# A change to a kernel

A Trainium2 kernel in raw Bass. Each change is traced through the code before it is run; then its result is given, and at the end why.

## The inputs

The reference program's inputs, by name, type and shape:

~~~text
x: float32 [32, 112, 512]
ctx_2048: float32 [32, 375, 512]
mask_Bx1xSxS2_ff0: float32 [32, 1, 112, 375]
L0_xattn_Wq: float32 [512, 512]
L0_xattn_bq: float32 [512]
L0_xattn_Wk: float32 [512, 128]
L0_xattn_bk: float32 [128]
L0_xattn_Wv: float32 [512, 128]
L0_xattn_bv: float32 [128]
L0_xattn_Wo: float32 [512, 512]
L0_xattn_bo: float32 [512]
L0_xattn_gamma: float32 [512]
L0_xattn_beta: float32 [512]
L1_xattn_Wq: float32 [512, 512]
L1_xattn_bq: float32 [512]
L1_xattn_Wk: float32 [512, 128]
L1_xattn_bk: float32 [128]
L1_xattn_Wv: float32 [512, 128]
L1_xattn_bv: float32 [128]
L1_xattn_Wo: float32 [512, 512]
L1_xattn_bo: float32 [512]
L1_xattn_gamma: float32 [512]
L1_xattn_beta: float32 [512]
~~~

## The kernel

This version passes the check below. Parts that the changes do not touch are left out, as marked.

~~~python
import concourse.bass as bass
from concourse import mybir
from contextlib import ExitStack
F32 = mybir.dt.float32
BF16 = mybir.dt.bfloat16
U32 = mybir.dt.uint32
I32 = mybir.dt.int32
ALU = mybir.AluOpType
ACT = mybir.ActivationFunctionType
AX_X = mybir.AxisListType.X
B, S, S2, D = 32, 112, 375, 512
NH, NKV, HD = 32, 8, 16
NG = NH // NKV
LAYERS = 2
PAR = 2
P = 128
DC = D // P
KC = 3
KCS = S2 // KC
GL = NG * S
SCALE = float(HD) ** -0.5
EPS = 1e-6
LOWEST = -3.0e38
UNITS = LAYERS * B // PAR
PER = B // PAR
TERMS = [(0, 0), (0, 1), (1, 0), (1, 1), (0, 2), (2, 0)]
NT = len(TERMS)
KT = NT * HD
PARTS = 3
KM = KT + PARTS
MLOADS = 4
MROW = B * S * S2 // (MLOADS * KCS)
BLOADS = 4
BROW = B * S * S2 // (BLOADS * P)
assert MROW * MLOADS * KCS == B * S * S2 == BROW * BLOADS * P
# ... lines 36 to 46 stand in the diff
    post = i - 1 + p
    proj = i + 1
    stored = i - 1
    return main, ahead, post, proj, stored
def exists(p, i):
    return tuple(0 <= n < UNITS for n in units(p, i))
def layers(p, i):
    return tuple(0 if n < PER else 1 for n in units(p, i))
def starts_layer(p, i):
    return isinstance(i, int) and (p, i) == (0, PER - 1)
def first_values(p, i):
    return isinstance(i, int) and (p, i) == (1, -1)
def first_outputs(p, i):
    return isinstance(i, int) and (p, i) == (1, 0)
def need(eng, sem, value):
    if isinstance(value, int) and value <= 0:
        return
    eng.wait_ge(sem, value)
# ... lines 65 to 67 left out
def cross_attention_two_layers(nc, xT_d, x_d, ctxT_d, mask_d, mflat_d, W, out):
    y_d = nc.dram_tensor("y_mid", (B, S, D), F32, kind="Internal").ap()
    yT_d = nc.dram_tensor("yT_mid", (B, P, DC * S), F32, kind="Internal").ap()
    mbits_d = mflat_d.rearrange("n p m -> (n p m)").rearrange("(n p m) -> n p m", n=BLOADS, p=P)
    with ExitStack() as ctx:
        def sb(name, shape, dt=F32):
            return ctx.enter_context(nc.sbuf_tensor(name, shape, dt))
        def ps(name, shape, dt=F32):
            return ctx.enter_context(nc.psum_tensor(name, shape, dt))
        def sem(name):
            return ctx.enter_context(nc.semaphore(name))
        def two(make, name, *a):
            return [make(f"{name}{n}", *a) for n in range(2)]
        wq = two(sb, "wq", [P, DC, NG, P])
        wk = two(sb, "wk", [P, DC, P])
        wv = two(sb, "wv", [P, DC, P])
        wo = two(sb, "wo", [P, NG, D])
        bq = two(sb, "bq", [P, NG])
        bqs = two(sb, "bqs", [P, NG])
        bk = two(sb, "bk", [P, 1])
        bv = two(sb, "bv", [KCS, P])
        bo = two(sb, "bo", [S, D])
        gamma = two(sb, "gamma", [S, D])
        beta = two(sb, "beta", [S, D])
        ident = sb("ident", [P, P])
        ident4 = sb("ident4", [S, NG, S])
        negident = sb("negident", [S, S], BF16)
        neghalf = sb("neghalf", [S, 1])
        zero = sb("zero", [S, 1])
        pause = sb("pause", [S, 1])
        warm = sb("warm", [1, 1])
        mcols = sb("mcols", [P, BLOADS])
        mcol = sb("mcol", [P, 1])
# ... lines 101 to 110 stand in the diff
        kr = sb("kr", [P, S2])
        kp = two(sb, "kp", [P, PARTS, S2], BF16)
        qs = two(sb, "qs", [P, NKV, GL], BF16)
        ks = two(sb, "ks", [P, NKV, S2], BF16)
        vs = two(sb, "vs", [KCS, KC, NKV, HD, 2])
        scratch = sb("scratch", [S, 2, S2])
# ... lines 117 to 121 left out
        probs = sb("probs", [P, PIECES, 2, GL])
        mbits = probs[:, :, :, :].rearrange("p a b c -> p (a b c)").bitcast(U32)
        oraw = [sb(f"oraw{h}", [P, GL]) for h in range(2)]
        oc = sb("oc", [P, GL])
        osum = sb("osum", [P, GL])
        orec = sb("orec", [P, GL])
        on = sb("on", [P, GL])
        res = sb("res", [S, D])
# ... lines 130 to 132 left out
        veps = sb("veps", [S, 1])
        rstd = sb("rstd", [S, 1])
        zg = sb("zg", [S, D])
        y = two(sb, "y", [S, D])
        yT = sb("yT", [P, DC, S])
        sc = [ps(f"sc{h}", [P, 512]) for h in range(2)]
        ms = [ps(f"ms{h}", [P, 2, 512]) for h in range(2)]
        pv = ps("pv", [P, 512])
        job = ps("job", [P, 512])
# ... lines 142 to 150 left out
        flag_col = sem("flag_col")
        flag_row = sem("flag_row")
        flag_ok = sem("flag_ok")
        ctx_in = two(sem, "ctx_in")
        mask_in = two(sem, "mask_in")
        xT_in = two(sem, "xT_in")
# ... lines 157 to 168 stand in the diff
        k_p3 = two(sem, "k_p3")
        q_p1 = two(sem, "q_p1")
        q_r = two(sem, "q_r")
        q_p2 = two(sem, "q_p2")
        q_p3 = two(sem, "q_p3")
        v_ready = two(sem, "v_ready")
        yT_ready = two(sem, "yT_ready")
        stack = [two(sem, f"stack{p}") for p in range(2)]
# ... lines 177 to 189 left out
        on_ready = two(sem, "on_ready")
        res_ready = two(sem, "res_ready")
        o_evac = two(sem, "o_evac")
        ln = two(sem, "ln")
        rs_ready = two(sem, "rs_ready")
# ... lines 195 to 197 left out
        yT_out = two(sem, "yT_out")
# ... lines 199 to 201 left out
        def _(sp):
            def count(value):
                return value if isinstance(value, int) else sp.snap(value)
            def batch(p, n, layer):
                return count(2 * n + p - B * layer)
            def load_ctx(p, n, layer):
                b, before = batch(p, n, layer), count(n)
                need(sp, v_ps[p], before)
                need(sp, k_ps[p], before)
                sp.dma_start(ctxT[p][:, :, :].rearrange("p a b -> p (a b)"), ctxT_d[b]).then_inc(ctx_in[p], 16)
            def load_mask(p, n, layer):
                b, before = batch(p, n, layer), count(2 * PIECES * n)
# ... lines 214 to 225 stand in the diff
                sp.wait_ge(sc_ps[p], half)
                need(sp, res_ready[p], before)
                need(sp, y_out[p], stored)
                src = x_d if layer == 0 else y_d
                sp.dma_start(xin[p][:, :], src[b]).then_inc(x_in[p], 16)
            def store_y(p, n, layer):
                b, made = batch(p, n, layer), count(n + 1)
                sp.wait_ge(y_ready[p], made)
                dst = y_d if layer == 0 else out
                sp.dma_start(dst[b], y[p][:, :]).then_inc(y_out[p], 16)
            def store_yT(p, n):
                b, made = batch(p, n, 0), count(n + 1)
                sp.wait_ge(yT_ready[p], made)
                sp.dma_start(yT_d[b], yT[:, :, :].rearrange("p a b -> p (a b)")).then_inc(yT_out[p], 16)
            def stack_terms(p, h, dst, src, which, of=range(PARTS)):
                for t, parts in enumerate(TERMS):
                    if parts[which] not in of:
                        continue
                    sp.dma_start(dst[HD * t:HD * t + HD, 4 * h:4 * h + 4, :].rearrange("d g n -> d (g n)"),
                                 src[64 * h:64 * h + 64, parts[which], :]).then_inc(stack[p][h], 16)
            def max_rows(p, h, value):
                sp.wait_ge(mt_evac[p], value)
                sp.dma_start(qs[p][KT:KM, 4 * h:4 * h + 4, :].rearrange("p g n -> p (g n)"), mT[:, :])\
                  .then_inc(m_rows[p][h], 16)
            def outputs(p, h, value):
                sp.wait_ge(pv_evac[p][h], value)
                sp.dma_start(osum[64 * h:64 * h + 64, :], oraw[h][1::2, :]).then_inc(sum_in[p], 16)
                sp.dma_start(oc[64 * h:64 * h + 64, :], oraw[h][0::2, :]).then_inc(o_in[p], 16)
            def slot(p, i, has, lay):
                main, ahead, post, proj, stored = units(p, i)
                m_ok, a_ok, p_ok, j_ok, s_ok = has
                o = 1 - p
                more = not isinstance(ahead, int) or 0 <= ahead + 1 < UNITS
                if j_ok:
                    keys, queries = count(proj + 1), count(2 * proj + 2)
                if m_ok:
                    outs = count(main + 1)
                    if p_ok:
                        weighted = count(2 * post + 2)
                if a_ok:
                    load_mask(o, ahead, lay[1])
                    stack_terms(o, 1, ks[o], kp[o], 1)
                if p_ok:
                    outputs(o, 1, count(post + 1))
                if a_ok:
# ... lines 271 to 302 stand in the diff
                    load_wk(1, w_in[1])
                    load_wq(1, w_in[1])
                    load_wv(1, w_in[1])
                    load_wo(1, w_in[1])
            def load_row(dst, L, key, landed):
                n = dst[L].shape[0]
                sp.dma_start(dst[L][:, :], W[L][key].to_broadcast([n, dst[L].shape[1]])).then_inc(landed, 16)
            def load_wk(L, landed):
                sp.dma_start(wk[L][:, :, :].rearrange("p a b -> p (a b)"), W[L]["Wk"]).then_inc(landed, 16)
                sp.dma_start(bk[L][:, :], W[L]["bk"]).then_inc(landed, 16)
            def load_wq(L, landed):
                sp.dma_start(wq[L][:, :, :, :].rearrange("p a b c -> p (a b c)"), W[L]["Wq"]).then_inc(landed, 16)
                sp.dma_start(bq[L][:, :], W[L]["bq"]).then_inc(landed, 16)
            def load_wv(L, landed):
                sp.dma_start(wv[L][:, :, :].rearrange("p a b -> p (a b)"), W[L]["Wv"]).then_inc(landed, 16)
                load_row(bv, L, "bv", landed)
            def load_wo(L, landed):
                sp.dma_start(wo[L][:, :, :].rearrange("p a b -> p (a b)"), W[L]["Wo"]).then_inc(landed, 16)
                load_row(bo, L, "bo", landed)
                load_row(gamma, L, "gamma", landed)
                load_row(beta, L, "beta", landed)
            load_wk(0, w_k)
# ... lines 325 to 335 stand in the diff
                sp.wait_ge(y_out[p], 16 * UNITS)
        @block.gpsimd
        def _(pool):
            nc.gpsimd.memset(ident[:, :], 0.0).then_inc(ids, 1)
            nc.gpsimd.memset(ident4[:, :, :], 0.0).then_inc(ids, 1)
            nc.gpsimd.memset(negident[:, :], 0.0).then_inc(ids, 1)
            nc.gpsimd.memset(zero[:, :], 0.0).then_inc(ids, 1)
            nc.gpsimd.memset(neghalf[:, :], -0.5).then_inc(ids, 1)
# ... lines 344 to 347 left out
            nc.gpsimd.affine_select(out=ident4[:, :, :], in_=ident4[:, :, :], compare_op=ALU.not_equal, fill=1.0,
                                    base=0, pattern=[[0, NG], [-1, S]], channel_multiplier=1).then_inc(idd, 1)
            nc.gpsimd.affine_select(out=negident[:, :], in_=negident[:, :], compare_op=ALU.not_equal, fill=-1.0,
                                    base=0, pattern=[[-1, S]], channel_multiplier=1).then_inc(idd, 1)
            def slot(p, i, has, lay):
                main, ahead, post, proj, stored = units(p, i)
                m_ok, a_ok, p_ok, j_ok, s_ok = has
# ... lines 355 to 359 left out
                def max_parts(u, h, n, before):
                    cols = mx[u][:, HH * h:HH * h + HH]
                    done = 4 * (2 * n + h)
                    pool.wait_ge(max_done[u], PAIRS * n + PAIRS // 2 * (h + 1))
                    if before is not None:
                        pool.wait_ge(mt_ps[before[0]], before[1])
                    nc.gpsimd.tensor_tensor(mp[:, 0, :], cols, zero[:, :].to_broadcast([S, HH]), ALU.add).then_inc(m_part[u], 1)
                    pool.wait_ge(m_part[u], done + 1)
                    nc.gpsimd.tensor_tensor(mr[:, :], cols, mp[:, 0, :], ALU.subtract).then_inc(m_part[u], 1)
                    pool.wait_ge(m_part[u], done + 2)
                    nc.gpsimd.tensor_tensor(mp[:, 1, :], mr[:, :], zero[:, :].to_broadcast([S, HH]), ALU.add).then_inc(m_part[u], 1)
                    pool.wait_ge(m_part[u], done + 3)
                    nc.gpsimd.tensor_tensor(mp[:, 2, :], mr[:, :], mp[:, 1, :], ALU.subtract)\
                      .then_inc(m_part[u], 1)
                def weighted(h):
                    cols = slice(GL // 2 * h, GL // 2 * (h + 1))
                    if h == 0:
# ... lines 377 to 415 stand in the diff
            def slot(p, i, has, lay):
                main, ahead, post, proj, stored = units(p, i)
                m_ok, a_ok, p_ok, j_ok, s_ok = has
                o = 1 - p
                if starts_layer(p, i):
                    act.wait_ge(w_in[1], 16 * NW[1])
                    act.wait_ge(consts, 3)
                def exp(k):
                    if not m_ok:
                        return
                    if k == 0 and p_ok:
                        act.wait_ge(pv_ps[o], 2 * post + 1)
                    if k == HALF and p_ok:
                        act.wait_ge(pv_ps[o], 2 * post + 2)
                    for j in range(2):
                        act.wait_ge(sc_ps[p], 2 * (PIECES * main + k) + j + 1)
                        nc.scalar.activation(probs[0:KCS, k, j, :], sc[j][0:KCS, 0:GL], ACT.Exp)\
                          .then_inc(exp_done[p], 1)
                def pv_out(u, h, n, before):
                    act.wait_ge(pv_ps[u], 2 * n + h + 1)
                    if before is not None:
                        need(act, sum_in[1 - u], 32 * before)
                        need(act, o_in[1 - u], 32 * before)
                    nc.scalar.copy(oraw[h][:, :], pv[:, 0:GL]).then_inc(pv_evac[u][h], 1)
                def m_out(u, h, n, before):
                    act.wait_ge(mt_ps[u], 2 * n + h + 1)
# ... lines 442 to 491 stand in the diff
                            nc.scalar.copy(qp[:, 1, cols], qr[:, cols]).then_inc(q_p2[p], 1)
            act.wait_ge(warm_set, 1)
            nc.scalar.activation(warm[:, :], warm[:, :], ACT.Exp)
            act.wait_ge(w_k, 16 * NK)
            act.wait_ge(consts, 2)
            run(act, slot)
        @block.vector
        def _(dve):
            nc.vector.memset(warm[:, :], 0.0).then_inc(warm_set, 1)
            for p in range(PAR):
                nc.vector.memset(qs[p][:, :, :].bitcast(U32), 0)
                nc.vector.memset(ks[p][:, :, :], 1.0)
                last = nc.vector.memset(vs[p][:, :, :, :, 1], 1.0)
            last.then_inc(consts, 1)
            dve.wait_ge(w_q, 16 * NQ)
            nc.vector.tensor_scalar(bqs[0][:, :], bq[0][:, :], SCALE, None, ALU.mult).then_inc(consts, 1)
# ... lines 508 to 516 left out
            def slots(masked):
                def slot(p, i, has, lay):
                    main, ahead, post, proj, stored = units(p, i)
                    m_ok, a_ok, p_ok, j_ok, s_ok = has
# ... lines 521 to 528 left out
                    def maximum(j):
                        dve.wait_ge(ms_ps[o], PAIRS * ahead + j + 1)
                        if masked:
                            nc.vector.tensor_tensor(scratch[:, :, :], ms[j % 2][0:S, :, 0:S2],
                                                    mask[o][:, :].unsqueeze(1).to_broadcast([S, 2, S2]), ALU.add)\
                              .then_inc(m_masked[o], 1)
                            dve.wait_ge(m_masked[o], PAIRS * ahead + j + 1)
                            nc.vector.tensor_reduce(mx[o][:, 2 * j:2 * j + 2], scratch[:, :, :], AX_X, ALU.max)\
                              .then_inc(max_done[o], 1)
                            dve.wait_ge(max_done[o], PAIRS * ahead + j + 1)
                        else:
                            nc.vector.tensor_reduce(mx[o][:, 2 * j:2 * j + 2], ms[j % 2][0:S, :, 0:S2], AX_X, ALU.max)\
                              .then_inc(max_done[o], 1)
# ... lines 542 to 549 left out
                    def reciprocal(n):
                        if n == 0:
                            dve.wait_ge(sum_in[o], 32 * (post + 1))
                        nc.vector.reciprocal(orec[:, S * n:S * n + S], osum[:, S * n:S * n + S])\
                          .then_inc(o_rec[o], 1)
                    def residual():
                        dve.wait_ge(o_ps[p], stored + 1)
                        dve.wait_ge(res_ready[p], stored + 1)
                        nc.vector.tensor_tensor(tsum[:, :], job[0:S, 0:D], res[:, :], ALU.add)\
                          .then_inc(o_evac[p], 1)
                    def statistics():
                        dve.wait_ge(o_evac[p], stored + 1)
                        nc.vector.bn_stats(stats[:, :], tsum[:, :]).then_inc(ln[p], 1)
                    def deviation():
                        dve.wait_ge(ln[p], 3 * stored + 1)
                        nc.vector.memset(pause[:, :], 0.0)
                        nc.vector.bn_aggr(mv[:, :], stats[:, :]).then_inc(ln[p], 1)
                        dve.wait_ge(ln[p], 3 * stored + 2)
                        nc.vector.tensor_scalar(veps[:, :], mv[:, 1:2], EPS, None, ALU.add).then_inc(ln[p], 1)
                    def centred():
                        nc.vector.scalar_tensor_tensor(out=zg[:, :], in0=tsum[:, :], scalar=mv[:, 0:1], in1=gamma[lay[4]][:, :],
                                                       op0=ALU.subtract, op1=ALU.mult).then_inc(zg_ready[p], 1)
                    def result_rows():
                        dve.wait_ge(rs_ready[p], stored + 1)
                        dve.wait_ge(zg_ready[p], stored + 1)
                        need(dve, y_out[p], 16 * stored)
                        if not isinstance(stored, int) or 0 < stored <= PER:
                            need(dve, t_ps[p], stored if lay[4] == 0 else PER)
                        nc.vector.scalar_tensor_tensor(out=y[p][:, :], in0=zg[:, :], scalar=rstd[:, 0:1], in1=beta[lay[4]][:, :],
                                                       op0=ALU.mult, op1=ALU.add).then_inc(y_ready[p], 1)
                    for k in range(PIECES):
                        if k == 0 and a_ok and masked:
# ... lines 582 to 607 stand in the diff
            with dve.If(any_mask == 0):
                run(dve, slots(False))
            with dve.Else():
                run(dve, slots(True))
        @block.tensor
        def _(pe):
            def slots(masked):
                def slot(p, i, has, lay):
                    main, ahead, post, proj, stored = units(p, i)
                    m_ok, a_ok, p_ok, j_ok, s_ok = has
# ... lines 618 to 624 left out
                    job_free = [(o_evac[p], stored + 1) if s_ok else (mt_evac[p], 2 * main + 1) if m_ok else None]
                    def take_job_bank():
                        if job_free[0] is not None:
                            pe.wait_ge(*job_free[0])
                    def scores(k):
                        chunk, groups = piece(k)
                        if k == 0 or k == HALF:
                            pe.wait_ge(m_rows[p][k // HALF], 16 * (main + 1))
                        rows = slice(KCS * chunk, KCS * chunk + KCS)
                        for j, g in enumerate(groups):
# ... lines 635 to 638 left out
                            last = nc.tensor.matmul(sc[j][0:KCS, 0:GL], ks[p][0:KM, g, rows], qs[p][0:KM, g, :],
                                                    start=True, stop=not masked)
                            if masked:
                                last = nc.tensor.matmul(sc[j][0:KCS, 0:GL], mask[p][:, rows],
# ... lines 643 to 645 left out
                    def maximum(j):
                        if j % (PAIRS // 2) == 0:
                            pe.wait_ge(stack[o][2 * j // PAIRS], 16 * NSTACK * (ahead + 1))
                        if j >= 2:
                            pe.wait_ge(max_done[o], PAIRS * ahead + j - 1)
                        elif m_ok:
                            pe.wait_ge(max_done[p], PAIRS * main + PAIRS - 1 + j)
                        for n in range(2):
                            g, c = (2 * j + n) // NG, (2 * j + n) % NG
                            last = nc.tensor.matmul(ms[j % 2][0:S, n, 0:S2], qs[o][0:KT, g, S * c:S * c + S], ks[o][0:KT, g, :],
                                                    start=True, stop=True)
                        last.then_inc(ms_ps[o], 1)
                    def values(u, h, n):
# ... lines 659 to 668 left out
                        for chunk in range(KC):
                            pe.wait_ge(exp_done[u], 2 * (PIECES * n + HALF * h + 2 * chunk + 2))
                            for j in range(4):
                                last = nc.tensor.matmul(pv[32 * j:32 * j + 32, 0:GL],
# ... lines 673 to 675 left out
                        last.then_inc(pv_ps[u], 1)
# ... lines 677 to 682 left out
                    def project_values(chunks):
                        if 0 in chunks:
                            take_job_bank()
                        for c in chunks:
                            for t in range(DC):
                                last = nc.tensor.matmul(job[0:KCS, P * c:P * c + P], ctxT[o][:, t, KCS * c:KCS * c + KCS],
                                                        wv[lay[1]][:, t, :], start=(t == 0), stop=(t == DC - 1))
                        if KC - 1 in chunks:
                            last.then_inc(v_ps[o], 1)
                            job_free[0] = (v_ready[o], ahead + 1)
                    def project_keys(chunks):
                        if 0 in chunks:
                            if p_ok:
                                pe.wait_ge(pv_evac[o][1], post + 1)
                            pe.wait_ge(ctx_in[p], 16 * (proj + 1))
                        for t in chunks:
                            last = nc.tensor.matmul(pv[:, 0:S2], wk[lay[3]][:, t, :], ctxT[p][:, t, :],
# ... lines 700 to 717 stand in the diff
                        elif p_ok:
                            pe.wait_ge(pv_evac[o][1], post + 1)
                        pe.wait_ge(y_ready[p], stored + 1)
                        for t in range(DC):
# ... lines 722 to 769 stand in the diff
            pe.wait_ge(w_k, 16 * NK)
            pe.wait_ge(w_q, 16 * NQ)
            slots(False)(*FIRST, exists(*FIRST), layers(*FIRST))
            pe.wait_ge(idd, 3)
            pe.wait_ge(flag_col, BLOADS + 1)
# ... lines 775 to 777 left out
            with pe.If(any_mask == 0):
                run(pe, slots(False), after=FIRST)
            with pe.Else():
                run(pe, slots(True), after=FIRST)
FIRST = (0, -1)
def run(eng, slot, after=None):
    def at(i):
# ... lines 785 to 837 left out
~~~

## The check

Each version is built for the chip and then run in the instruction-level simulator with its race detector on. The run must end, and the outputs must be finite and agree with the reference within bounds. A version can fail by a data race, a semaphore race, a deadlock, NaN or inf, wrong values, a read of memory that it has not written, or a refusal by the build. The simulator fills memory that was never written with NaN and refuses most reads of bytes that still belong to an earlier tile. The race detector takes semaphore waits and drains, with what follows from them, as order. Queue order serves between TensorE's matmuls and transposes, except in the row-tile case below; on another engine it does not order a compute instruction's write after an earlier compute instruction's read, whatever the distance. It also counts as data races, when nothing orders them, two engines on one PSUM bank and 32-partition quadrant, reads included; two matmuls from different row tiles of one tiling mode into one bank and quadrant; and two Pool instructions in which different Q7 cores both read or both write the same 16 partitions, the cores being counted from each operand's start partition. A wait on an engine's compute instruction covers its earlier compute instructions. Most reads of SBUF or PSUM bytes last written under another tensor's name are refused, padding included.

## Change 1, to the kernel above

~~~diff
--- before.py
+++ after.py
@@ -36,11 +36,25 @@
 PIECES = 12
 HALF = PIECES // 2
 PAIRS = NH // 2
-PAIRS_AT = [2, 2, 1, 2, 0, 1, 1, 1, 2, 2, 1, 1]
-PAIR0 = [sum(PAIRS_AT[:k]) for k in range(PIECES + 1)]
+PAIRS_AT = [[1, 1, 1, 1, 1, 1, 1, 2, 1, 2, 2, 2], [1, 1, 1, 1, 2, 1, 1, 1, 2, 2, 2, 1]]
+PAIR0 = [[sum(at[:k]) for k in range(PIECES + 1)] for at in PAIRS_AT]
 HH = NH // 2
 NSTACK = 2 * NT
-assert KCS * KC == S2 and PAIR0[-1] == PAIRS and KM <= P and PAIR0[7] >= PAIRS // 2
+LATE_HEADS_AT = [{}, {0: (2,), 1: (3,)}]
+HEADS_AT = [{10: (0,), 11: (1,)}, {8: (0,), 9: (1,), 10: (2,), 11: (3,)}]
+KEYS_AT = [{2: (0,), 3: (1, 2), 4: (3,)}, {2: (0, 1), 3: (2, 3)}]
+VALUES_AT = [{1: (0, 1), 2: (2,)}, {4: (0, 1), 5: (2,)}]
+QUERIES_AT = [{4: (0,), 5: (1,), 6: (2,), 7: (3,)}, {}]
+COLUMNS_AT = [(9, 3), (7, 2)]
+TURNED_AT = [6, 6]
+FIRST_HALF_AT = [8, 7]
+QUERY_PARTS_AT = [7, 4]
+RESIDUAL_AT = [0, 1]
+ROWS_AT = [4, 3]
+RECIPROCALS_AT = [4, 4]
+KEYS_END = [max(at) for at in KEYS_AT]
+VALUES_END = [max(at) for at in VALUES_AT]
+assert KCS * KC == S2 and KM <= P and all(at[-1] == PAIRS and at[n[0]] >= PAIRS // 2 for at, n in zip(PAIR0, COLUMNS_AT))
 def units(p, i):
     main = i
     ahead = i + p
@@ -101,10 +115,10 @@
         mrow = sb("mrow", [1, 2])
         mflag = sb("mflag", [1, 1], I32)
         ctxT = two(sb, "ctxT", [P, DC, S2])
-        xT = two(sb, "xT", [P, DC, S])
+        xT = sb("xT", [P, DC, PAR, S])
         xin = two(sb, "xin", [S, D])
         mask = two(sb, "mask", [S, S2])
-        qf = sb("qf", [P, GL])
+        qf = sb("qf", [P, PAR, GL])
         qr = sb("qr", [P, GL])
         qp = sb("qp", [P, PARTS, GL], BF16)
         kf = sb("kf", [P, S2])
@@ -157,12 +171,12 @@
         x_in = two(sem, "x_in")
         k_ps = two(sem, "k_ps")
         v_ps = two(sem, "v_ps")
-        q_ps = two(sem, "q_ps")
+        q_ps = sem("q_ps")
         o_ps = two(sem, "o_ps")
         t_ps = two(sem, "t_ps")
         mt_ps = two(sem, "mt_ps")
         k_evac = two(sem, "k_evac")
-        q_evac = two(sem, "q_evac")
+        q_evac = sem("q_evac")
         k_p1 = two(sem, "k_p1")
         k_r = two(sem, "k_r")
         k_p2 = two(sem, "k_p2")
@@ -214,12 +228,12 @@
                 need(sp, sc_ps[p], before)
                 sp.dma_start(mask[p][:, :], mask_d[b]).then_inc(mask_in[p], 16)
             def load_xT(p, n, layer):
-                b, before = batch(p, n, layer), count(n)
+                b, before = batch(p, n, layer), count(NG * n)
                 turned = count(16 * (n - PER) + 16) if layer == 1 else 0
-                need(sp, q_ps[p], before)
+                need(sp, q_ps, before)
                 need(sp, yT_out[p], turned)
                 src = xT_d if layer == 0 else yT_d
-                sp.dma_start(xT[p][:, :, :].rearrange("p a b -> p (a b)"), src[b]).then_inc(xT_in[p], 16)
+                sp.dma_start(xT[:, :, p, :], src[b].rearrange("p (a b) -> p a b", a=DC)).then_inc(xT_in[p], 16)
             def load_x(p, n, layer):
                 b, before, half = batch(p, n, layer), count(n), count(2 * (PIECES * n + HALF))
                 stored = count(16 * (n - PER) + 16) if layer == 1 else 0
@@ -271,32 +285,44 @@
                     stack_terms(o, 1, qs[o], qp, 0)
                 if m_ok:
                     max_rows(p, 1, count(2 * main + 2))
+                turned = stored if p == 1 else stored - 1
+                if not isinstance(turned, int) and lay[4] == 0 or isinstance(turned, int) and 0 <= turned < PER:
+                    store_yT(o, turned)
                 if s_ok:
                     store_y(p, stored, lay[4])
-                if more and not (isinstance(ahead, int) and ahead + 1 == 0):
-                    after = lay[3] if not isinstance(ahead, int) else 0 if ahead + 1 < PER else 1
-                    load_ctx(o, ahead + 1, after)
-                    load_xT(o, ahead + 1, after)
+                if p == 1 and (not isinstance(proj, int) or 0 < proj + 1 < UNITS):
+                    after = lay[3] if not isinstance(proj, int) else 0 if proj + 1 < PER else 1
+                    for u in range(PAR):
+                        load_xT(u, proj + 1, after)
+                if more and p == 0 and not (isinstance(ahead, int) and ahead + 1 == 0):
+                    load_ctx(o, ahead + 1, lay[3] if not isinstance(ahead, int) else 0 if ahead + 1 < PER else 1)
                 if m_ok:
                     load_x(p, main, lay[0])
                 if j_ok:
                     sp.wait_ge(k_p3[p], keys)
                     stack_terms(p, 0, ks[p], kp[p], 1)
+                if more and p == 1 and not (isinstance(ahead, int) and ahead + 1 == 0):
+                    load_ctx(o, ahead + 1, lay[3] if not isinstance(ahead, int) else 0 if ahead + 1 < PER else 1)
+                if j_ok:
                     sp.wait_ge(q_p1[p], queries)
                     stack_terms(p, 0, qs[p], qp, 0, of=(0,))
+                    if p == 1:
+                        sp.wait_ge(q_p2[p], queries)
+                        stack_terms(p, 0, qs[p], qp, 0, of=(1,))
+                if a_ok and p == 1:
+                    max_rows(o, 0, count(2 * ahead + 1))
                 if m_ok:
                     if p_ok:
                         sp.wait_ge(on_ready[o], weighted)
                     outputs(p, 0, outs)
-                if a_ok:
+                if a_ok and p == 0:
                     max_rows(o, 0, count(2 * ahead + 1))
                 if j_ok:
-                    sp.wait_ge(q_p2[p], queries)
-                    stack_terms(p, 0, qs[p], qp, 0, of=(1,))
+                    if p == 0:
+                        sp.wait_ge(q_p2[p], queries)
+                        stack_terms(p, 0, qs[p], qp, 0, of=(1,))
                     sp.wait_ge(q_p3[p], queries)
                     stack_terms(p, 0, qs[p], qp, 0, of=(2,))
-                if s_ok and lay[4] == 0:
-                    store_yT(p, stored)
                 if isinstance(i, int) and (p, i) == FIRST:
                     load_wo(0, w_in[0])
                 if isinstance(i, int) and (p, i) == (1, 1):
@@ -325,11 +351,11 @@
             load_ctx(0, 0, 0)
             load_wq(0, w_q)
             load_xT(0, 0, 0)
+            load_xT(1, 0, 0)
             for n in range(BLOADS):
                 sp.dma_start(mbits[:, BROW * n:BROW * (n + 1)], mbits_d[n]).then_inc(mf_in[n], 16)
             load_wv(0, w_v)
             load_ctx(1, 0, 0)
-            load_xT(1, 0, 0)
             sp.wait_ge(consts, 1)
             run(sp, slot)
             for p in range(PAR):
@@ -377,39 +403,67 @@
                         pool.wait_ge(o_in[o], 32 * (post + 1))
                     pool.wait_ge(o_rec[o], 4 * post + 2 * h + 2)
                     nc.gpsimd.tensor_tensor(on[:, cols], oc[:, cols], orec[:, cols], ALU.mult).then_inc(on_ready[o], 1)
-                if m_ok:
-                    max_parts(p, 1, main, (p, 2 * main + 1))
-                if s_ok:
-                    pool.wait_ge(ln[p], 3 * (stored + 1))
-                    nc.gpsimd.tensor_tensor(rstd[:, :], veps[:, :], neghalf[:, :], ALU.pow).then_inc(rs_ready[p], 1)
-                if p_ok:
-                    pool.wait_ge(x_in[o], 16 * (post + 1))
-                    if s_ok:
-                        pool.wait_ge(o_evac[p], stored + 1)
-                    nc.gpsimd.tensor_tensor(res[:, :], xin[o][:, :], bo[lay[2]][:, :], ALU.add).then_inc(res_ready[o], 1)
-                if j_ok:
+                def key_parts():
                     pool.wait_ge(k_p1[p], proj + 1)
                     nc.gpsimd.tensor_tensor(kr[:, :], kf[:, :], kp[p][:, 0, :], ALU.subtract).then_inc(k_r[p], 1)
                     pool.wait_ge(k_p2[p], proj + 1)
                     nc.gpsimd.tensor_tensor(kp[p][:, 2, :], kr[:, :], kp[p][:, 1, :], ALU.subtract).then_inc(k_p3[p], 1)
-                if p_ok:
-                    weighted(0)
-                if a_ok:
-                    max_parts(o, 0, ahead, (p, 2 * main + 2) if m_ok else None)
-                if j_ok:
+                def query_rests():
                     for h in range(2):
                         cols = slice(GL // 2 * h, GL // 2 * (h + 1))
                         pool.wait_ge(q_p1[p], 2 * proj + h + 1)
-                        nc.gpsimd.tensor_tensor(qr[:, cols], qf[:, cols], qp[:, 0, cols], ALU.subtract)\
+                        nc.gpsimd.tensor_tensor(qr[:, cols], qf[:, p, cols], qp[:, 0, cols], ALU.subtract)\
                           .then_inc(q_r[p], 1)
-                if p_ok:
-                    weighted(1)
-                if j_ok:
+                def query_parts():
                     for h in range(2):
                         cols = slice(GL // 2 * h, GL // 2 * (h + 1))
                         pool.wait_ge(q_p2[p], 2 * proj + h + 1)
                         nc.gpsimd.tensor_tensor(qp[:, 2, cols], qr[:, cols], qp[:, 1, cols], ALU.subtract)\
                           .then_inc(q_p3[p], 1)
+                def deviations():
+                    pool.wait_ge(ln[p], 3 * (stored + 1))
+                    nc.gpsimd.tensor_tensor(rstd[:, :], veps[:, :], neghalf[:, :], ALU.pow).then_inc(rs_ready[p], 1)
+                def residual_rows():
+                    pool.wait_ge(x_in[o], 16 * (post + 1))
+                    if s_ok:
+                        pool.wait_ge(o_evac[p], stored + 1)
+                    nc.gpsimd.tensor_tensor(res[:, :], xin[o][:, :], bo[lay[2]][:, :], ALU.add).then_inc(res_ready[o], 1)
+                if m_ok:
+                    max_parts(p, 1, main, (p, 2 * main + 1))
+                if p == 0:
+                    if s_ok:
+                        deviations()
+                    if p_ok:
+                        residual_rows()
+                    if j_ok:
+                        key_parts()
+                    if p_ok:
+                        weighted(0)
+                    if a_ok:
+                        max_parts(o, 0, ahead, (p, 2 * main + 2) if m_ok else None)
+                    if j_ok:
+                        query_rests()
+                    if p_ok:
+                        weighted(1)
+                    if j_ok:
+                        query_parts()
+                else:
+                    if s_ok:
+                        deviations()
+                    if j_ok:
+                        key_parts()
+                    if p_ok:
+                        residual_rows()
+                    if j_ok:
+                        query_rests()
+                    if p_ok:
+                        weighted(0)
+                    if a_ok:
+                        max_parts(o, 0, ahead, (p, 2 * main + 2) if m_ok else None)
+                    if j_ok:
+                        query_parts()
+                    if p_ok:
+                        weighted(1)
             run(pool, slot)
         @block.scalar
         def _(act):
@@ -442,50 +496,61 @@
                     if before is not None:
                         need(act, m_rows[before[0]][1 - h], 16 * before[1])
                     nc.scalar.copy(mT[:, :], job[0:PARTS * HH, 0:S]).then_inc(mt_evac[u], 1)
+                def k_out():
+                    act.wait_ge(k_ps[p], proj + 1)
+                    if a_ok:
+                        act.wait_ge(k_r[o], ahead + 1)
+                    if m_ok:
+                        act.wait_ge(stack[p][0], 16 * NSTACK * (main + 1))
+                        act.wait_ge(stack[p][1], 16 * NSTACK * (main + 1))
+                    nc.scalar.activation(kf[:, :], pv[:, 0:S2], ACT.Identity, bias=bk[lay[3]][:, 0:1])\
+                      .then_inc(k_evac[p], 1)
+                    act.wait_ge(k_evac[p], proj + 1)
+                    nc.scalar.copy(kp[p][:, 0, :], kf[:, :]).then_inc(k_p1[p], 1)
+                def q_out(heads):
+                    act.wait_ge(q_ps, NG * proj + heads[-1] + 1)
+                    if heads[0] == 0:
+                        for u in range(PAR):
+                            need(act, q_r[u], 2 * proj)
+                    for c in heads:
+                        nc.scalar.activation(qf[:, :, S * c:S * c + S],
+                                             job[:, PAR * S * (c % 2):PAR * S * (c % 2 + 1)].rearrange("p (u l) -> p u l", u=PAR),
+                                             ACT.Identity, bias=bqs[lay[3]][:, c:c + 1], scale=SCALE).then_inc(q_evac, 1)
+                def rows_out():
+                    act.wait_ge(t_ps[p], stored + 1)
+                    if not isinstance(stored, int) or 2 * stored + p > 0:
+                        need(act, yT_out[o], 16 * (stored + p))
+                    nc.scalar.copy(yT[:, :, :].rearrange("p a b -> p (a b)"), pv[:, 0:GL])\
+                      .then_inc(yT_ready[p], 1)
                 for k in range(PIECES):
                     exp(k)
                     if k == 0 and p_ok:
                         pv_out(o, 1, post, post + o)
-                    if k == 4 and j_ok:
-                        act.wait_ge(k_ps[p], proj + 1)
-                        if a_ok:
-                            act.wait_ge(k_r[o], ahead + 1)
-                        if m_ok:
-                            act.wait_ge(stack[p][0], 16 * NSTACK * (main + 1))
-                            act.wait_ge(stack[p][1], 16 * NSTACK * (main + 1))
-                        nc.scalar.activation(kf[:, :], pv[:, 0:S2], ACT.Identity, bias=bk[lay[3]][:, 0:1])\
-                          .then_inc(k_evac[p], 1)
-                        act.wait_ge(k_evac[p], proj + 1)
-                        nc.scalar.copy(kp[p][:, 0, :], kf[:, :]).then_inc(k_p1[p], 1)
-                    if k == 3 and m_ok:
-                        m_out(p, 1, main, (p, main + 1))
-                    if k == 5 and j_ok:
+                    if k == KEYS_END[p] + 1 and j_ok:
                         act.wait_ge(k_r[p], proj + 1)
                         nc.scalar.copy(kp[p][:, 1, :], kr[:, :]).then_inc(k_p2[p], 1)
-                    if k == 6 and s_ok and lay[4] == 0:
-                        act.wait_ge(t_ps[p], stored + 1)
-                        if not isinstance(stored, int) or 2 * stored + p > 0:
-                            need(act, yT_out[o], 16 * (stored + p))
-                        nc.scalar.copy(yT[:, :, :].rearrange("p a b -> p (a b)"), pv[:, 0:GL])\
-                          .then_inc(yT_ready[p], 1)
-                    if k == 6 and j_ok:
-                        act.wait_ge(q_ps[p], proj + 1)
+                    if k == COLUMNS_AT[p][1] and m_ok:
+                        m_out(p, 1, main, (p, main + 1))
+                    if k == KEYS_END[p] and j_ok:
+                        k_out()
+                    if k == TURNED_AT[p] and s_ok and lay[4] == 0:
+                        rows_out()
+                    if k in QUERIES_AT[p] and j_ok:
+                        q_out(QUERIES_AT[p][k])
+                    if k == QUERY_PARTS_AT[p] and j_ok:
                         if a_ok:
                             act.wait_ge(q_r[o], 2 * (ahead + 1))
                             act.wait_ge(stack[o][0], 16 * NSTACK * (ahead + 1))
                             act.wait_ge(stack[o][1], 16 * NSTACK * (ahead + 1))
-                        for c in range(NG):
-                            nc.scalar.activation(qf[:, S * c:S * c + S], job[:, S * c:S * c + S], ACT.Identity,
-                                                 bias=bqs[lay[3]][:, c:c + 1], scale=SCALE).then_inc(q_evac[p], 1)
                         for h in range(2):
                             cols = slice(GL // 2 * h, GL // 2 * (h + 1))
-                            act.wait_ge(q_evac[p], NG * proj + 2 * h + 2)
-                            nc.scalar.copy(qp[:, 0, cols], qf[:, cols]).then_inc(q_p1[p], 1)
-                    if k == 7 and m_ok:
+                            act.wait_ge(q_evac, NG * proj + 2 * h + 2)
+                            nc.scalar.copy(qp[:, 0, cols], qf[:, p, cols]).then_inc(q_p1[p], 1)
+                    if k == FIRST_HALF_AT[p] and m_ok:
                         pv_out(p, 0, main, main + p if p_ok else None)
-                    if k == 7 and a_ok:
+                    if k == COLUMNS_AT[p][0] and a_ok:
                         m_out(o, 0, ahead, (p, main + 1) if m_ok else None)
-                    if k == 8 and j_ok:
+                    if k == QUERY_PARTS_AT[p] + 2 and j_ok:
                         for h in range(2):
                             cols = slice(GL // 2 * h, GL // 2 * (h + 1))
                             act.wait_ge(q_r[p], 2 * proj + h + 1)
@@ -582,26 +647,20 @@
                             dve.wait_ge(mask_in[o], 16 * (ahead + 1))
                         if k == 7 and a_ok and not masked:
                             dve.wait_ge(mask_in[o], 16 * (ahead + 1))
-                        for step in range(max(PAIRS_AT[k], 1)):
-                            if a_ok and step < PAIRS_AT[k]:
-                                maximum(PAIR0[k] + step)
-                            if k == 0 and step == 0 and s_ok:
+                        for step in range(max(PAIRS_AT[p][k], 1)):
+                            if a_ok and step < PAIRS_AT[p][k]:
+                                maximum(PAIR0[p][k] + step)
+                            if k == RESIDUAL_AT[p] and step == 0 and s_ok:
                                 residual()
                                 statistics()
                                 deviation()
-                            if k == 2 and step == 0 and a_ok:
+                            if k == VALUES_END[p] and step == 0 and a_ok:
                                 values()
-                            if k == 4 and s_ok:
+                            if k == ROWS_AT[p] and step == 0 and s_ok:
                                 centred()
                                 result_rows()
-                            if k == 4 and p_ok:
-                                reciprocal(0)
-                            if k == 5 and p_ok:
-                                reciprocal(1)
-                            if k == 6 and p_ok:
-                                reciprocal(2)
-                            if k == 7 and p_ok:
-                                reciprocal(3)
+                            if step == 0 and 0 <= k - RECIPROCALS_AT[p] < NG and p_ok:
+                                reciprocal(k - RECIPROCALS_AT[p])
                 return slot
             dve.wait_ge(flag_ok, 2)
             any_mask = dve.value_load(mflag[0:1, 0:1], min_val=0, max_val=1)
@@ -700,18 +759,18 @@
                                                     start=(t == 0), stop=(t == DC - 1))
                         if DC - 1 in chunks:
                             last.then_inc(k_ps[p], 1)
-                    def project_outputs(heads):
+                    def project_outputs(u, n, layer, heads):
                         if 0 in heads:
                             take_job_bank()
-                            pe.wait_ge(on_ready[o], 2 * post + 1)
+                            pe.wait_ge(on_ready[u], 2 * n + 1)
                         if 2 in heads:
-                            pe.wait_ge(on_ready[o], 2 * post + 2)
+                            pe.wait_ge(on_ready[u], 2 * n + 2)
                         for c in heads:
-                            last = nc.tensor.matmul(job[0:S, 0:D], on[:, S * c:S * c + S], wo[lay[2]][:, c, :],
+                            last = nc.tensor.matmul(job[0:S, 0:D], on[:, S * c:S * c + S], wo[layer][:, c, :],
                                                     start=(c == 0), stop=(c == NG - 1))
                         if NG - 1 in heads:
-                            last.then_inc(o_ps[o], 1)
-                            job_free[0] = (o_evac[o], post + 1)
+                            last.then_inc(o_ps[u], 1)
+                            job_free[0] = (o_evac[u], n + 1)
                     def transpose_rows():
                         if j_ok:
                             pe.wait_ge(k_evac[p], proj + 1)
@@ -722,48 +781,47 @@
                             last = nc.tensor.transpose(pv[:, S * t:S * t + S], y[p][:, P * t:P * t + P], ident[0:S, 0:S])
                         last.then_inc(t_ps[p], 1)
                     def project_queries(heads):
+                        if heads[0] % 2 == 0:
+                            take_job_bank()
                         if 0 in heads:
-                            take_job_bank()
-                            pe.wait_ge(xT_in[p], 16 * (proj + 1))
+                            for u in range(PAR):
+                                pe.wait_ge(xT_in[u], 16 * (proj + 1))
                         for c in heads:
                             for t in range(DC):
-                                last = nc.tensor.matmul(job[:, S * c:S * c + S], wq[lay[3]][:, t, c, :], xT[p][:, t, :],
+                                last = nc.tensor.matmul(job[:, PAR * S * (c % 2):PAR * S * (c % 2 + 1)], wq[lay[3]][:, t, c, :],
+                                                        xT[:, t, :, :].rearrange("p u l -> p (u l)"),
                                                         start=(t == 0), stop=(t == DC - 1))
-                        if NG - 1 in heads:
-                            last.then_inc(q_ps[p], 1)
-                            job_free[0] = (q_evac[p], NG * (proj + 1))
+                        last.then_inc(q_ps, len(heads))
+                        job_free[0] = (q_evac, NG * proj + heads[-1] + 1)
                     for k in range(PIECES):
-                        pairs = iter(range(PAIR0[k], PAIR0[k + 1]) if a_ok else ())
+                        pairs = iter(range(PAIR0[p][k], PAIR0[p][k + 1]) if a_ok else ())
                         def next_maximum():
                             for j in [j for _, j in zip(range(1), pairs)]:
                                 maximum(j)
                         if m_ok:
                             scores(k)
-                        next_maximum()
+                        if k > 0 or p == 0:
+                            next_maximum()
+                        if k in LATE_HEADS_AT[p] and s_ok:
+                            project_outputs(p, stored, lay[4], LATE_HEADS_AT[p][k])
                         if k == 0 and p_ok:
                             values(o, 1, post)
-                        if k == 1 and a_ok:
-                            project_values((0, 1))
-                        if k == 2 and a_ok:
-                            project_values((2,))
-                        if k == 3 and j_ok:
-                            project_keys((0,))
-                        if k == 3 and m_ok:
+                        if k in KEYS_AT[p] and j_ok:
+                            project_keys(KEYS_AT[p][k])
+                        if k == COLUMNS_AT[p][1] and m_ok:
                             max_columns(p, 1, main)
-                        if k == 4 and j_ok:
-                            project_keys((1, 2, 3))
-                        if k == 5 and j_ok:
-                            project_queries((0, 1))
-                        if k == 6 and s_ok and lay[4] == 0:
+                        if k in VALUES_AT[p] and a_ok:
+                            project_values(VALUES_AT[p][k])
+                        if k == TURNED_AT[p] and s_ok and lay[4] == 0:
                             transpose_rows()
-                        if k == 6 and j_ok:
-                            project_queries((2, 3))
-                        if k == 7 and m_ok:
+                        if k in QUERIES_AT[p] and j_ok:
+                            project_queries(QUERIES_AT[p][k])
+                        if k == FIRST_HALF_AT[p] and m_ok:
                             values(p, 0, main)
-                        if k == 7 and a_ok:
+                        if k == COLUMNS_AT[p][0] and a_ok:
                             max_columns(o, 0, ahead)
-                        if k >= 8 and p_ok:
-                            project_outputs((k - 8,))
+                        if k in HEADS_AT[p] and p_ok:
+                            project_outputs(o, post, lay[2], HEADS_AT[p][k])
                         next_maximum()
                 return slot
             pe.wait_ge(idd, 3)
~~~

### Trace

1. Hunks in order.
- Constants: per-parity schedule tables; `PAIRS_AT` has two rows.
- SBUF: `xT` becomes one [P, DC, PAR, S] tensor; `qf` becomes [P, PAR, GL].
- Semaphores: `q_ps` and `q_evac` become single.
- `load_xT`: waits `q_ps` ≥ NG·n, writes `xT[:, :, p, :]`.
- SP slot: `store_yT(o, turned)` moves to the next slot; both `load_xT` run at p=1; `load_ctx`, `max_rows` and the stacks are reordered.
- Prologue: `load_xT(1, 0, 0)` moves earlier.
- Pool: reordered per parity; reads `qf[:, p, cols]`.
- ACT: `k_out`, `q_out`, `rows_out` placed by table.
- DVE: `residual`, `values`, rows and reciprocals placed by table.
- PE: `project_outputs` is split over two slots; queries cover both parities, at p=0 only; `job` and `pv` uses move.

2. Indices: main=i, ahead=i+p, post=i−1+p, proj=i+1, stored=i−1; UNITS=32, PER=16. Both `PAIRS_AT` rows sum to 16. PAIR0[0][9]=10 and PAIR0[1][7]=8 meet the assert. At p=1, k=0 the single pair is issued by the trailing `next_maximum()`.

3. Query counts. One head per k (4..7) gives `q_ps` += 1 per head and `q_evac` += 1 per `q_out`, so 4 per proj. Slot (0,−1) gives proj 0 values 1..4; proj 31 ends at 128. The output is 224 fp32 columns at 0 or 224, inside one bank. `xT[:, t, :, :]` is contiguous over (u l), 224 elements.

4. Is `xT` overwritten early? At (1,i) `load_xT(u, proj+1)` waits `q_ps` ≥ 4(proj+1), the last head of (0,i). PE at (0,i+1) waits `xT_in[u]` ≥ 16(i+3), which the prologue load plus loads at (1,−1)..(1,i) supply. Both sides are guarded.

5. Layer boundary. At (1,14), n=16, layer 1: the waits are `yT_out[u]` ≥ 16. `store_yT(0, stored)` is issued at p=1 and `store_yT(1, stored−1)` at p=0, 16 of each. The last case is n=31 at (1,29), needing 256 on both; parity 0 unit 15 is stored at (1,16) and parity 1 unit 15 at (0,17). `rows_out` at (1,i) waits `yT_out[0]` ≥ 16(stored+1), issued early in the same SP slot after `yT_ready[0]` of the previous slot; no cycle arises. How `run` peels (0,17), where lay[4]=1 but turned=15, lies in left-out lines.

6. The `job` bank at p=0. The slot starts with `job_free=(o_evac[0], stored+1)`; unit stored of parity 0 was projected whole at (1,i−1), k=8..11. Then: `project_values` k=1,2; `max_columns` k=3; queries k=4..7; `max_columns` k=9; heads 0,1 at k=10,11. In `project_queries`:
`if heads[0] % 2 == 0: take_job_bank()`.
Head 0 at k=4 takes the bank and writes `job[:, 0:224]`, then increments `q_ps` to 4·proj+1. Head 1 at k=5 has `heads[0] % 2 == 1`, takes no wait and writes `job[:, 224:448]`. ACT `q_out((0,))` at k=4 waits `q_ps` ≥ 4·proj+1 and reads `job[:, 0:224]` over all 128 partitions. Question: is the ACT read ordered before PE's head-1 write? The Trainium skill, PSUM — Partial Sum Buffer, states that two engines on one bank and quadrant collide even at disjoint columns, and the check counts this as a race.

7. PE waits between head 0 and head 1, in a middle slot (0,5). After head 0: trailing `next_maximum()` at k=4 has no pair left. At k=5: `scores(5)`, then `maximum(5)`, then head 1. `maximum(5)` waits `max_done[1]`, a DVE count that follows from `ms_ps`, not from ACT's `q_out`. The waits in `scores` are partly left out (lines 635–638). Since `sc[j]` is rewritten every k, any wait there for `exp_done` can at most cover `exp(4)`; on ACT the order is `exp(4)`, `k_out`, `q_out((0,))`, `exp(5)`, so `q_out((0,))` comes after `exp(4)` and is not covered. `exp(5)` needs `scores(5)`, so `scores(5)` cannot wait on it.

8. The first slot (0,−1) removes dependence on the left-out lines. main=−1, ahead=−1, post=−2, stored=−2: only j_ok holds. PE issues `project_keys` at k=2,3,4, then heads 0,1,2,3. `job_free[0]` is None at head 0. Head 0's four matmuls are followed directly by head 1's four, with no wait at all between them. ACT's `q_out((0,))` is released by `q_ps` ≥ 1 after head 0 and `k_out`. Nothing orders that read with head 1's writes into the same bank and all four quadrants. ACT's prior waits (`k_ps[0]` ≥ 1, `k_evac`, `q_ps` ≥ 1) all cover only instructions up to head 0. The pair is unordered on every schedule.

9. Head 2 at k=6 waits `q_evac` ≥ 4·proj+2, which closes the reuse of columns 0:224. Head 3 at k=7 again takes no wait and writes 224:448 while `q_out((2,))` reads 0:224: the same conflict a second time per slot. The passing version incremented `q_ps` only after all four heads, so ACT never read `job` during the projection; that removed condition is the order lost.

10. Split output projection. Heads 0,1 of (1, post) at (0,i), heads 2,3 at (1,i) k=0,1 with stored=i−1=post. At p=1, does any `job` matmul with start fall between? Values are at k=4,5 and columns at k=2,7, so the group stays whole. `o_ps[1]` rises at k=1 and DVE `residual` at k=1 waits for it. `max_columns` at k=2 sits in left-out lines.

11. `qf` reuse. `q_out` head 0 waits `q_r[u]` ≥ 2·proj for both u, covering Pool's reads of unit proj−1. ACT's own reads `qf[:, 1, cols]` precede `q_p1[1]`, which Pool waits for before `q_r[1]`. At p=1 k=4 the wait `q_evac` ≥ 4·proj+4 was reached in slot (0,i). `qp` and `qr` are guarded by `q_r[o]` and `stack[o]`; these orders hold.

12. `pv` at p=0: keys k=2..4, `k_out` k=4, transposes k=6 after `k_evac`, `values` k=8 with its waits left out. At p=1, `project_keys` reads `ctxT[1]` after `ctx_in[1]`. `load_ctx(0, ahead+1)` waits `v_ps[0]` ≥ ahead+1 from PE k=5; SP has issued the key stacks first. These come later in the run than slot (0,−1), the first slot, whose conflict stands ahead of them.

13. Weighing. The build has nothing printed to refuse: SBUF growth is 1792 bytes for `qf`, `xT` is unchanged in total. The certain fault is in steps 6 to 8: ACT's `q_out((0,))` read of `job` against PE's head-1 matmuls into the same bank, with no semaphore between them, already in slot (0,−1). Possible deadlocks or boundary faults from the reordering would come later. The forecast is a data race, reported as a PSUM bank conflict.

Verdict before the run: it fails with a data race (chance of passing: 5 in 100).

### Result

The version failed with a data race.

~~~text
PsumBankConflict: PSUM bank conflict (core 0): Activation READ(job) and the earlier PE WRITE(job) both use PSUM bank 7, partitions 0-31, and nothing orders them: the earlier instruction is PE instruction #12 and engine Activation is only synchronized with PE instructions through #8.
Prior Instruction I-8088 :  PE Matmult out=[dt.float32@job_set+224:[[512, 128], [1, 224]]] in=[dt.float32@xT_set+672:[[896, 128], [1, 224]], dt.float32@wq0_set+1664:[[2048, 128], [1, 128]]] start_tensor_calc=False stop_tensor_calc=True tile_size=(128, 128) tile_position=(0, 0)  update:S[q_ps]++1
Current Instruction I-2319 : ACT Activation wait:S[q_ps]>=1 out=[dt.float32@qf_set:[[896, 128], [448, 2], [1, 112]]] in=[dt.float32@job_set:[[512, 128], [1, 224]], dt.float32@bqs0_set:[[4, 128], [1, 1]], 0.25, 0] func=ActivationFunctionType.Identity  update:S[q_evac]++1
~~~

## Trying a fix

Steps 6 to 8 found it: PE #12, head 1's last matmul at `job_set+224`, against ACT's `q_ps>=1` read, ordered only through #8. The repair can make each odd head await the preceding `q_evac`; the line `if heads[0] % 2 == 0:` prevents that, for step 9's head 3 too.

~~~diff
--- before.py
+++ after.py
@@ -782,6 +782,5 @@
                         last.then_inc(t_ps[p], 1)
                     def project_queries(heads):
-                        if heads[0] % 2 == 0:
-                            take_job_bank()
+                        take_job_bank()
                         if 0 in heads:
                             for u in range(PAR):
~~~

Heads 1, 2 and 3 now wait for `q_evac` at 4·proj+1, +2 and +3, the evacuation of the head before, so neither bank accesses nor columns overlap. ACT's `q_out((0,))` depends on nothing from head 1, so no cycle appears. Counts and memory stay as they were. The remaining risk is a second fault in the reordered slots or the split output projection, whose `max_columns` and `values` waits are partly left out. Chance of passing: 80 in 100.

The patched version passed the check.

The pass confirms that odd heads lacked a wait for the evacuation before them; the patched version was not run on a chip. The patch cures the fault, for head 3 as for head 1, though no run tested head 3 alone. It ends the overlap of an odd head's matmuls with the preceding head's evacuation, which is the overlap that one bank and quadrant does not allow. Signalling `q_ps` once per pair of heads, with `q_out` reading both, is another place to mend.

## Why change 1 failed

The deciding rule is the check's: two engines on one PSUM bank and quadrant race unless ordered, reads included. The Trainium skill, PSUM — Partial Sum Buffer, agrees for disjoint columns: it names `PSUM_COLLISION` and mostly wrong reads. On a chip the result would be at risk whenever the two overlap in time (not run). Before the change, `q_ps` rose only under `if NG - 1 in heads`, after all heads.

The trace in hindsight. The forecast of the change was right. Step 8 decided it, with the first slot, where no left-out line matters to the pair. Step 7 rested in part on the left-out waits in `scores`; steps 5, 10 and 12 named left-out lines (`run`, `max_columns`, `values`). The patched version keeps the reordering, so those doubts and step 13's possible deadlocks are settled for the simulator only. Step 9's second conflict is closed there too: head 3 waits `q_evac` ≥ 4·proj+3.

To carry over. When a change makes PE signal partway through work that shares one PSUM bank, check that the next matmul into the bank and quadrants that the released reader uses is ordered after that reader; matmuls queued behind it on PE are then ordered too. Disjoint columns of one bank and quadrant do not count as separation.
